# A change to a kernel

A Trainium2 kernel in Tile for eight cores. Each change is traced through the code before it is run; then its result is given, and at the end why.

## The inputs

From the reference program:

~~~python
kernel_name = 'mk_adaln_d1_jaxref_r8_700f6c'
~~~

The reference program's inputs, by name, type and shape, before any split over the cores:

~~~text
L0_attn_hidden_states: bfloat16 [4, 1024, 128]
L0_attn_Wqkv: bfloat16 [384, 128]
L0_attn_bqkv: bfloat16 [384]
L0_attn_Wd: bfloat16 [128, 128]
L0_attn_bd: bfloat16 [128]
L0_ffn_Wq: bfloat16 [512, 128]
L0_ffn_keys: bfloat16 [4, 128, 2, 64]
L0_ffn_down_embed: bfloat16 [2048, 128]
L0_ffn_up_embed: bfloat16 [2048, 128]
L0_ffn_Wg: bfloat16 [512, 128]
L0_ffn_Wu: bfloat16 [512, 128]
L0_ffn_Wd: bfloat16 [128, 512]
L0_c: bfloat16 [4, 128]
L0_wmod: bfloat16 [128, 768]
~~~

## The kernel

This version passes the check below.

~~~python
import math
import numpy as np
import ml_dtypes
import concourse.bass as bass
import concourse.tile as tile
from concourse import mybir
from concourse.kernels.custom_comms.mesh import tile_mesh_allgather_device, tile_mesh_alltoall_device
BF = mybir.dt.bfloat16
F32 = mybir.dt.float32
U32 = mybir.dt.uint32
Alu = mybir.AluOpType
Act = mybir.ActivationFunctionType
AX = mybir.AxisListType
GRP = [list(range(8))]
NF = 15
def input_shard_spec():
    return {}
def _consts():
    cols = {}
    parts = []
    pos = 0
    def put(name, arr):
        nonlocal pos
        a = np.zeros((128, arr.shape[1]), np.float32)
        a[: arr.shape[0]] = arr
        cols[name] = (pos, arr.shape[1])
        parts.append(a)
        pos += arr.shape[1]
    put("ident", np.eye(128))
    loc = np.arange(128) % 32
    put("maskL", (np.arange(32)[None] < loc[:, None]).astype(np.float32))
    put("bones", np.repeat(np.eye(4), 32, 0))
    put("eye32", (np.arange(32)[None] == loc[:, None]).astype(np.float32))
    put("iota", np.tile(np.arange(128, dtype=np.float32)[None], (128, 1)))
    put("oneB", np.stack([(np.arange(128) // 32 == b) for b in range(4)]).astype(np.float32))
    c14 = np.zeros((128, 4))
    c14[14::32, 2:4] = 1.0
    put("c14", c14)
    t = np.arange(1024, dtype=np.float32)
    C, S = np.cos(t), np.sin(t)
    Tq = np.zeros((128, 1024))
    Tk = np.zeros((128, 1024))
    sc = 8.0 ** -0.5
    for hh in range(4):
        o = 32 * hh
        Tq[o : o + 2] = C
        Tq[o + 2 : o + 8] = 1
        Tq[o + 8 : o + 10] = C
        Tq[o + 10] = -S
        Tq[o + 11] = S
        Tq[o + 12] = -S
        Tq[o + 13] = S
        Tk[o : o + 2] = C
        Tk[o + 2 : o + 8] = 1
        Tk[o + 8] = -S
        Tk[o + 9] = S
        Tk[o + 10 : o + 12] = C
        Tk[o + 12] = -S
        Tk[o + 13] = S
        Tk[o + 14] = 1
    put("Tq", Tq * sc)
    put("Tk", Tk)
    cb = np.concatenate(parts, 1)
    qf = list(range(8)) + [0, 1, 1, 0, 1, 0]
    kf = list(range(8)) + [1, 0, 0, 1, 1, 0]
    arr = np.zeros((2, 128, 576), np.float32)
    for half in range(2):
        for g in range(2):
            for hh in range(4):
                head = half * 8 + hh * 2 + g
                for f in range(14):
                    arr[half, head * 8 + qf[f], g * 128 + hh * 32 + f] = 1
                    arr[half, head * 8 + kf[f], 256 + g * 128 + hh * 32 + f] = 1
        for c in range(64):
            arr[half, half * 64 + c, 512 + c] = 1
    bf = ml_dtypes.bfloat16
    return cb.astype(bf), cols, arr.reshape(256, 576).astype(bf)
def kernel(tc, ins, outs):
    nc = tc.nc
    out = outs[0]
    x = ins["L0_attn_hidden_states"]
    cb_np, CC, arr_np = _consts()
    NCB = cb_np.shape[1]
    cbd = nc.inline_tensor(cb_np, name="cbtab")
    arrd = nc.inline_tensor(arr_np, name="arrtab")
    pid = nc.partition_id()
    bidx = pid // 2
    half = pid % 2
    def mm(o, l, r, start=True, stop=True, **k):
        return nc.tensor.matmul(o, l, r, start=start, stop=stop, skip_group_check=True, **k)
    sp_cm = tc.sbuf_pool(name="main", bufs=1)
    sp = sp_cm.__enter__()
    cb = sp.tile([128, NCB], BF, name="cb")
    x_sb = sp.tile([128, 8, 128], BF, name="x_sb")
    arr = sp.tile([128, 576], BF, name="arr")
    wqkv = sp.tile([128, 3, 128], BF, name="wqkv")
    bqkv = sp.tile([128, 3], BF, name="bqkv")
    wmod = sp.tile([128, 768], BF, name="wmod")
    call = sp.tile([4, 128], BF, name="call")
    cown = sp.tile([128, 1], BF, name="cown")
    xres = sp.tile([128, 4, 128], BF, name="xres")
    wd_n = sp.tile([128, 128], BF, name="wd_n")
    bd = sp.tile([1, 128], BF, name="bd")
    wq_n = sp.tile([128, 4, 128], BF, name="wq_n")
    keys_n = sp.tile([128, 4, 128], BF, name="keys_n")
    down_n = sp.tile([128, 16, 128], BF, name="down_n")
    up_n = sp.tile([128, 16, 128], BF, name="up_n")
    wg_n = sp.tile([128, 4, 128], BF, name="wg_n")
    wu_n = sp.tile([128, 4, 128], BF, name="wu_n")
    wdf_n = sp.tile([128, 512], BF, name="wdf_n")
    def C(name, rows=128, a=0, n=None):
        p, w = CC[name]
        return cb[0:rows, p + a : p + a + (w if n is None else n)]
    c0 = CC["Tq"][0]
    nc.sync.dma_start(out=x_sb[:], in_=x[bass.ds(bidx, 1), :, :].rearrange("o (n p) d -> p (o n) d", p=128))
    nc.scalar.dma_start(out=cb[:, 0:c0], in_=cbd[:, 0:c0])
    nc.sync.dma_start(out=arr[:], in_=arrd[bass.ds(half * 128, 128), :])
    nc.scalar.dma_start(out=wqkv[:], in_=ins["L0_attn_Wqkv"].rearrange("(s p) d -> p s d", p=128))
    nc.sync.dma_start(out=cown[:], in_=ins["L0_c"][bass.ds(bidx, 1), :].rearrange("o p -> p o"))
    nc.scalar.dma_start(out=wmod[:], in_=ins["L0_wmod"][:, :])
    nc.sync.dma_start(out=bqkv[:], in_=ins["L0_attn_bqkv"].rearrange("(s p) -> p s", p=128))
    nc.scalar.dma_start(out=cb[:, c0:NCB], in_=cbd[:, c0:NCB])
    nc.sync.dma_start(out=call[:], in_=ins["L0_c"][:, :])
    nc.sync.dma_start(out=wd_n[:], in_=ins["L0_attn_Wd"][:, :])
    nc.sync.dma_start(out=bd[:], in_=ins["L0_attn_bd"].rearrange("(o d) -> o d", o=1))
    for t in range(4):
        nc.gpsimd.dma_start(out=xres[:, t, :], in_=x[:, bass.ds(pid * 32 + 256 * t, 32), :])
    wq = ins["L0_ffn_Wq"].rearrange("(p h n) d -> p n h d", p=2, h=4)
    nc.sync.dma_start(out=wq_n[0:64], in_=wq[0])
    nc.sync.dma_start(out=wq_n[64:128], in_=wq[1])
    nc.sync.dma_start(out=keys_n[:], in_=ins["L0_ffn_keys"].rearrange("h k p n -> k h (p n)"))
    nc.sync.dma_start(out=down_n[:], in_=ins["L0_ffn_down_embed"].rearrange("(a p) d -> p a d", p=128))
    nc.sync.dma_start(out=up_n[:], in_=ins["L0_ffn_up_embed"].rearrange("(a p) d -> p a d", p=128))
    nc.sync.dma_start(out=wg_n[:], in_=ins["L0_ffn_Wg"].rearrange("(a p) d -> p a d", p=128))
    nc.sync.dma_start(out=wu_n[:], in_=ins["L0_ffn_Wu"].rearrange("(a p) d -> p a d", p=128))
    nc.sync.dma_start(out=wdf_n[:], in_=ins["L0_ffn_Wd"][:, :])
    ident = C("ident")
    iota = C("iota")
    hT = sp.tile([128, 1024], BF, name="hT")
    xn = sp.tile([128, 8, 128], BF, name="xn")
    QF = [sp.tile([128, 1024], BF, name=f"QF{g}") for g in range(2)]
    KF = [sp.tile([128, 1024], BF, name=f"KF{g}") for g in range(2)]
    AV = [sp.tile([128, 64], BF, name=f"AV{i}") for i in range(8)]
    Ep = sp.tile([128, 4, 8, 2, 32], BF, name="Ep")
    dInit = sp.tile([128, 8, 72], BF, name="dInit")
    ones = sp.tile([128, 1], BF, name="ones")
    nc.vector.memset(ones[:], 1.0)
    ones1 = sp.tile([1, 128], BF, name="ones1")
    nc.vector.memset(ones1[:], 1.0)
    nhalf = sp.tile([128, 8], F32, name="nhalf")
    nc.gpsimd.memset(nhalf[:], -0.5)
    send = [sp.tile([64, 8, 32], BF, name=f"send{t}") for t in range(4)]
    recv = [sp.tile([64, 8, 32], BF, name=f"recv{t}") for t in range(4)]
    modv = sp.tile([128, 2], F32, name="modv")
    MOD = sp.tile([128, 512], F32, name="MOD")
    wdT = sp.tile([64, 2, 128], BF, name="wdT")
    BIAS = sp.tile([128, 128], F32, name="BIAS")
    rla = tc.sbuf_pool(name="rolla", bufs=2)
    ra = rla.__enter__()
    rl = tc.sbuf_pool(name="roll", bufs=2)
    rp = rl.__enter__()
    fl3 = lambda t: t.rearrange("p a b -> p (a b)")
    def silu_small(dst, src, shape, tagn):
        th = sp.tile(shape, F32, name="th" + tagn)
        nc.scalar.activation(th[:], src, Act.Tanh, scale=0.5)
        nc.vector.tensor_scalar(th[:], th[:], 1.0, 0.5, Alu.add, Alu.mult)
        nc.vector.tensor_tensor(dst, th[:], src, Alu.mult)
    pcm = tc.psum_pool(name="ps", bufs=1)
    pp = pcm.__enter__()
    NS, NW = 3, 2
    def S(nm="S", shape=(128, 512), dt=F32):
        return pp.tile(list(shape), dt, name=nm, tag="S", bufs=NS)
    def TF(nm="TF", shape=(128, 8, 64), dt=F32):
        return pp.tile(list(shape), dt, name=nm, tag="TF")
    def TU(nm="TU", shape=(128, 8, 32), dt=F32):
        return pp.tile(list(shape), dt, name=nm, tag="TU")
    def RAt(nm="RA", shape=(128, 128), dt=F32):
        return pp.tile(list(shape), dt, name=nm, tag="RA")
    def Wt(nm="w", shape=(128, 512), dt=F32, tail=False):
        return pp.tile(list(shape), dt, name=nm, tag="w", bufs=NW)
    scown = sp.tile([128, 1], BF, name="scown")
    st = sp.tile([128, 8, 6], F32, name="st")
    mv = sp.tile([128, 8, 2], F32, name="mv")
    rstd = sp.tile([128, 8], F32, name="rstd")
    WA = sp.tile([128, 576], BF, name="WA")
    BA = sp.tile([128, 4], F32, name="BA")
    prod = sp.tile([128, 2, 512], BF, name="prod")
    dE = sp.tile([128, 8, 8], F32, name="dE")
    Vs = sp.tile([128, 64, 8], F32, name="Vs")
    gate = {}
    def stats(c):
        ns = range(c * 4, c * 4 + 4)
        for n in ns:
            nc.vector.bn_stats(st[:, n, :], x_sb[:, n, :])
        for n in ns:
            nc.vector.bn_aggr(mv[:, n, :], st[:, n, :])
        r = slice(c * 4, c * 4 + 4)
        nc.vector.tensor_scalar(rstd[:, r], mv[:, r, 1], 1e-5, None, Alu.add)
        gate["pool"] = nc.gpsimd.tensor_tensor(rstd[:, r], rstd[:, r], nhalf[:, r], Alu.pow)
    stats(0)
    silu_small(scown[:], cown[:], [128, 1], "a")
    mps = TU("mps", (128, 2))
    mm(mps[:, 0:1], wmod[:, 0:128], scown[:])
    mm(mps[:, 1:2], wmod[:, 128:256], scown[:], start=False)
    nc.vector.tensor_copy(modv[:, 0:1], mps[:, 0:1])
    nc.vector.tensor_scalar(modv[:, 1:2], mps[:, 1:2], 1.0, None, Alu.add)
    wps = Wt("wps")
    mm(wps[:, 0:256], wqkv[:, 0, :], arr[:, 0:256])
    mm(wps[:, 256:512], wqkv[:, 1, :], arr[:, 256:512], start=False)
    nc.scalar.copy(WA[:, 0:512], wps[:])
    wps2 = Wt("wps2")
    mm(wps2[:, 0:64], wqkv[:, 2, :], arr[:, 512:576])
    nc.scalar.copy(WA[:, 512:576], wps2[:, 0:64])
    bps = RAt("bps")
    for o in range(4):
        mm(bps[:, o : o + 1], arr[:, o * 128 : o * 128 + 128], bqkv[:, o // 2 : o // 2 + 1], start=(o == 0))
    nc.vector.tensor_tensor(BA[:], bps[:, 0:4], C("c14"), Alu.add)
    stats(1)
    def lnorm(c):
        tp = S("tp", (128, 512), BF)
        for n in range(c * 4, c * 4 + 4):
            gate["dve"] = nc.vector.tensor_scalar(xn[:, n, :], x_sb[:, n, :], mv[:, n, 0:1], rstd[:, n : n + 1], Alu.subtract, Alu.mult)
            gate["pe"] = nc.tensor.transpose(tp[:, (n % 4) * 128 : (n % 4) * 128 + 128], xn[:, n, :], ident)
        gate["act"] = nc.scalar.activation(hT[:, c * 512 : c * 512 + 512], tp[:], Act.Identity, bias=modv[:, 0:1], scale=modv[:, 1:2])
    def feats(c):
        cs = slice(c * 512, c * 512 + 512)
        for g in range(2):
            for a, (F, T) in enumerate(((QF, "Tq"), (KF, "Tk"))):
                o = a * 2 + g
                fp = S("fp")
                mm(fp[:], WA[:, o * 128 : o * 128 + 128], hT[:, cs])
                if a == 0:
                    nc.vector.scalar_tensor_tensor(F[g][:, cs], fp[:], BA[:, o : o + 1], C(T)[:, cs], Alu.add, Alu.mult)
                else:
                    fa = rp.tile([128, 512], BF, name="fa")
                    nc.scalar.activation(fa[:], fp[:], Act.Identity, bias=BA[:, o : o + 1])
                    nc.vector.tensor_tensor(F[g][:, cs], fa[:], C(T)[:, cs], Alu.mult)
    def diagv(c):
        vp = Wt("vp", (128, 4, 64))
        for n in range(4):
            mm(vp[:, n, :], hT[:, (c * 4 + n) * 128 : (c * 4 + n) * 128 + 128], WA[:, 512:576], start=(n == 0))
        dg = Wt("dg", (128, 32))
        for g in range(2):
            cs = slice(c * 512, c * 512 + 512)
            nc.vector.tensor_tensor(prod[:, g, :], QF[g][:, cs], KF[g][:, cs], Alu.mult)
            for i in range(4):
                k = i * 128
                mm(dg[:, i * 8 + g : i * 8 + 8 : 2], prod[:, g, k : k + 128], C("bones"), start=(g == 0 and i == 0))
        r = slice(c * 4, c * 4 + 4)
        nc.scalar.activation(fl3(dE[:, r, :]), dg[:], Act.Exp)
        nc.scalar.copy(fl3(Vs[:, c * 32 : c * 32 + 32, :]), fl3(vp[:]))
        nc.vector.tensor_tensor(
            dInit[:, r, 0:64].rearrange("p i (h c) -> p i h c", c=8),
            Vs[:, c * 32 : c * 32 + 32, :].rearrange("p (i h) c -> p i h c", i=4),
            dE[:, r, :].unsqueeze(3).to_broadcast([128, 4, 8, 8]),
            Alu.mult,
        )
    def packed(c):
        for hh in range(4):
            ep = S("ep", (128, 8, 32))
            r = slice(32 * hh, 32 * hh + NF)
            for i in range(4):
                for g in range(2):
                    for s in range(4):
                        sl = slice((c * 4 + i) * 128 + 32 * s, (c * 4 + i) * 128 + 32 * s + 32)
                        mm(ep[32 * s : 32 * s + 32, i * 2 + g, :], QF[g][r, sl], KF[g][r, sl], start=(i == 0 and g == 0))
            nc.scalar.activation(Ep[:, hh, c * 4 : c * 4 + 4].rearrange("p b c d -> p (b c d)"), fl3(ep[:]), Act.Exp)
    def scores(i):
        ET = ra.tile([128, i + 1, 8, 128], BF, name=f"ET{i}", tag=f"ET{i % 4}", bufs=1)
        qs = slice(i * 128, i * 128 + 128)
        for j0 in range(0, i + 1, 4):
            nj = min(4, i + 1 - j0)
            for pr in range(4):
                g, hp = pr // 2, pr % 2
                s2 = [S("s_"), S("s_")]
                for jj in range(nj):
                    for h2 in range(2):
                        hh = hp * 2 + h2
                        r = slice(32 * hh, 32 * hh + NF)
                        js = slice((j0 + jj) * 128, (j0 + jj) * 128 + 128)
                        mm(s2[h2][:, jj * 128 : jj * 128 + 128], KF[g][r, js], QF[g][r, qs], start=(jj == 0))
                for h2 in range(2):
                    h = (hp * 2 + h2) * 2 + g
                    nc.scalar.activation(ET[:, j0 : j0 + nj, h, :], s2[h2][:, 0 : nj * 128].rearrange("p (j q) -> p j q", q=128), Act.Exp)
        return ET
    def tphase(i, ET):
        EpL = ra.tile([128, 4, 2, 32], BF, name="EpL")
        nc.vector.tensor_tensor(
            EpL[:], Ep[:, :, i, :, :], C("maskL").unsqueeze(1).to_broadcast([128, 8, 32]).rearrange("p (a b) d -> p a b d", a=4), Alu.mult
        )
        dZ = ra.tile([128, 8], F32, name="dZ")
        nc.vector.reduce_sum(dZ[:], EpL[:].rearrange("p a b d -> p (a b) d"), axis=AX.X)
        nc.vector.tensor_tensor(dInit[:, i, 64:72], dZ[:], dE[:, i, :], Alu.add)
        Z = TU("Z", (128, 8))
        mm(Z[:], ident, dInit[:, i, 64:72])
        for j in range(i):
            for h in range(8):
                mm(Z[:, h : h + 1], ET[:, j, h, :], ones[:, 0:1], start=False)
        for s in range(1, 4):
            for h in range(8):
                mm(Z[32 * s : 32 * s + 32, h : h + 1], ET[0 : 32 * s, i, h, 32 * s : 32 * s + 32], ones[0 : 32 * s, 0:1], start=False)
        Zi = ra.tile([128, 8], F32, name="Zi", bufs=3)
        nc.vector.reciprocal(Zi[:], Z[:])
        F = ra.tile([128, 8, 32], BF, name="F0")
        FT = ra.tile([128, 8, 32], BF, name="FT0")
        nc.vector.tensor_tensor(F[:], EpL[:].rearrange("p a b d -> p (a b) d"), Zi[:].unsqueeze(2).to_broadcast([128, 8, 32]), Alu.mult)
        nc.vector.transpose(fl3(FT[:]), fl3(F[:]))
        TT = ra.tile([128, 8, 32], BF, name="T1")
        nc.vector.tensor_tensor(TT[:], FT[:], C("eye32").unsqueeze(1).to_broadcast([128, 8, 32]), Alu.add)
        fap = lambda h, r: F[r, h, :]
        ftap = lambda h, r: FT[r, h, :]
        for k in range(1, 6):
            if k < 5:
                tf = TF()
                for h in range(8):
                    for s in range(4):
                        r = slice(32 * s, 32 * s + 32)
                        mm(tf[r, h, 0:32], ftap(h, r), fap(h, r), start=(h == 0))
                        if k < 4:
                            mm(tf[r, h, 32:64], fap(h, r), ftap(h, r), start=False)
            if k > 1:
                tu = TU()
                for h in range(8):
                    for s in range(4):
                        r = slice(32 * s, 32 * s + 32)
                        mm(tu[r, h, :], fap(h, r), TT[r, h, :], start=(h == 0))
                TN = ra.tile([128, 8, 32], BF, name=f"T{k}", bufs=3 if k == 5 else 2)
                nc.vector.tensor_tensor(TN[:], tu[:], TT[:], Alu.add)
                TT = TN
            if k < 5:
                w = 64 if k < 4 else 32
                FN = ra.tile([128, 8, w], BF, name=f"F{k}")
                nc.scalar.copy(FN[:], tf[:, :, 0:w])
                fap = lambda h, r, FN=FN: FN[r, h, 0:32]
                ftap = lambda h, r, FN=FN: FN[r, h, 32:64]
        return TT, Zi
    def chain(i, ET, TT, Zi):
        RA = RAt("RA", (128, 256))
        mm(RA[:, 0:64], ident, dInit[:, i, 0:64])
        for j in range(i):
            for h in range(8):
                mm(RA[:, h * 8 : h * 8 + 8], ET[:, j, h, :], AV[j][:, h * 8 : h * 8 + 8], start=False)
        for s in range(4):
            r = slice(32 * s, 32 * s + 32)
            if s:
                for h in range(8):
                    mm(RA[r, h * 8 : h * 8 + 8], ET[0 : 32 * s, i, h, 32 * s : 32 * s + 32], AV[i][0 : 32 * s, h * 8 : h * 8 + 8], start=False)
            R = ra.tile([128, 64], BF, name="R")
            nc.vector.tensor_tensor(
                R[r, :].rearrange("p (h c) -> p h c", c=8),
                RA[r, 0:64].rearrange("p (h c) -> p h c", c=8),
                Zi[r, :].unsqueeze(2).to_broadcast([32, 8, 8]),
                Alu.mult,
            )
            for h in range(8):
                mm(RA[r, 64 + h * 8 : 72 + h * 8], TT[r, h, :], R[r, h * 8 : h * 8 + 8], start=(h == 0))
            nc.vector.tensor_copy(AV[i][r, :], RA[r, 64:128])
        mm(RA[0:64, 128:256], AV[i][:], ident)
        nc.vector.tensor_copy(fl3(send[i // 2][:, (i % 2) * 4 : (i % 2) * 4 + 4, :]), RA[0:64, 128:256])
        if i % 2 == 1:
            tile_mesh_alltoall_device(tc, recv[i // 2][:], send[i // 2][:], replica_groups=GRP)
    lnorm(0)
    feats(0)
    lnorm(1)
    packed(0)
    ET = {0: scores(0)}
    diagv(0)
    TP = {0: tphase(0, ET[0])}
    feats(1)
    ET[1] = scores(1)
    TP[1] = tphase(1, ET[1])
    packed(1)
    diagv(1)
    ET[2] = scores(2)
    for i in range(8):
        chain(i, ET[i], *TP[i])
        if i + 3 < 8:
            ET[i + 3] = scores(i + 3)
        if i + 2 < 8:
            TP[i + 2] = tphase(i + 2, ET[i + 2])
    with tc.issue_after(gate["dve"].ins), tc.issue_after(gate["act"].ins), tc.issue_after(gate["pool"].ins), tc.issue_after(gate["pe"].ins):
        sc4 = sp.tile([4, 128], F32, name="sc4")
        silu_small(sc4[:], call[:], [4, 128], "b")
        sc3 = sp.tile([4, 3, 128], BF, name="sc3")
        scr = sp.tile([4, 128], F32, name="scr")
        nc.vector.tensor_copy(sc3[:, 0, :], sc4[:])
        nc.vector.tensor_tensor(scr[:], sc4[:], sc3[:, 0, :], Alu.subtract)
        nc.vector.tensor_copy(sc3[:, 1, :], scr[:])
        nc.vector.tensor_tensor(scr[:], scr[:], sc3[:, 1, :], Alu.subtract)
        nc.vector.tensor_copy(sc3[:, 2, :], scr[:])
        tq = Wt("tq", (128, 3, 4), BF)
        for n in range(3):
            nc.tensor.transpose(tq[:, n, :], sc3[:, n, :], ident[0:4, 0:4])
        scT = sp.tile([128, 3, 4], BF, name="scT")
        nc.vector.tensor_copy(scT[:], tq[:])
        mods = sp.tile([4, 768], F32, name="mods")
        for c, (lo, hi) in enumerate(((0, 512), (512, 768))):
            m4 = Wt("m4")
            for n in range(3):
                mm(m4[0:4, 0 : hi - lo], scT[:, n, :], wmod[:, lo:hi], start=(n == 0), stop=(n == 2))
            nc.scalar.copy(mods[:, lo:hi], m4[0:4, 0 : hi - lo])
        mexp = sp.tile([4, 512], F32, name="mexp")
        mabs = sp.tile([4, 128], F32, name="mabs")
        sgn = sp.tile([4, 128], F32, name="sgn")
        for src, dst in ((256, 0), (640, 384)):
            nc.scalar.activation(mabs[:], mods[:, src : src + 128], Act.Abs)
            nc.gpsimd.tensor_scalar(sgn[:], mods[:, src : src + 128], 0.0, 2.0, Alu.is_ge, Alu.mult)
            nc.gpsimd.tensor_scalar(sgn[:], sgn[:], -1.0, None, Alu.add)
            nc.gpsimd.tensor_scalar(mabs[:], mabs[:], 0.25, None, Alu.max)
            nc.gpsimd.tensor_tensor(mexp[:, dst : dst + 128], sgn[:], mabs[:], Alu.mult)
        nc.gpsimd.tensor_copy(mexp[:, 128:256], mods[:, 384:512])
        nc.gpsimd.tensor_scalar(mexp[:, 256:384], mods[:, 512:640], 1.0, None, Alu.add)
        oneB = sp.tile([4, 128], F32, name="oneB")
        nc.gpsimd.tensor_copy(oneB[:], C("oneB", 4))
        me = Wt("me")
        mm(me[:], oneB[:], mexp[:])
        nc.scalar.copy(MOD[:], me[:])
        gaT, sbT, cbT, gbT = (MOD[:, k * 128 : k * 128 + 128] for k in range(4))
        keysT = sp.tile([128, 4, 128], BF, name="keysT")
        downT = sp.tile([128, 16, 128], BF, name="downT")
        wgT = sp.tile([128, 4, 128], BF, name="wgT")
        wuT = sp.tile([128, 4, 128], BF, name="wuT")
        wdfT = sp.tile([128, 4, 128], BF, name="wdfT")
        wdfull = sp.tile([128, 128], BF, name="wdfull")
        def tgrp(dst, srcs):
            t1 = Wt("t1", (128, 1024), BF)
            for n, sr in enumerate(srcs):
                nc.tensor.transpose(t1[:, n * 128 : n * 128 + 128], sr, ident)
            nc.scalar.copy(dst, t1[:, 0 : len(srcs) * 128])
        for a in range(4):
            tgrp(fl3(downT[:, a * 4 : a * 4 + 4, :]), [down_n[:, a * 4 + n, :] for n in range(4)])
        tgrp(fl3(keysT[:]), [keys_n[:, n, :] for n in range(4)])
        tgrp(fl3(wgT[:]), [wg_n[:, n, :] for n in range(4)])
        tgrp(fl3(wuT[:]), [wu_n[:, n, :] for n in range(4)])
        tgrp(fl3(wdfT[:]), [wdf_n[:, n * 128 : n * 128 + 128] for n in range(4)])
        t1 = Wt("t1", (128, 1024), BF)
        nc.tensor.transpose(t1[:, 0:128], wd_n[:], ident)
        nc.tensor.transpose(t1[0:64, 128:256], wd_n[:, 0:64], ident)
        nc.tensor.transpose(t1[0:64, 256:384], wd_n[:, 64:128], ident)
        nc.scalar.copy(wdfull[:], t1[:, 0:128])
        nc.scalar.copy(fl3(wdT[:]), t1[0:64, 128:384])
        Wc = sp.tile([128, 1024], BF, name="Wc")
        for p in range(2):
            wcp = Wt("wcp")
            for h in range(4):
                r = slice(64 * p, 64 * p + 64)
                mm(wcp[:, h * 128 : h * 128 + 128], wq_n[r, h, :], keysT[r, h, :], start=(h == 0))
            nc.scalar.copy(Wc[:, p * 512 : p * 512 + 512], wcp[:])
        bvb = sp.tile([128, 128], BF, name="bvb")
        nc.gpsimd.tensor_copy(bvb[:], bqkv[:, 2:3].to_broadcast([128, 128]))
        bp = Wt("bp")
        mm(bp[:, 0:128], bvb[:], wdfull[:], stop=False)
        mm(bp[:, 0:128], ones1[:], bd[:], start=False)
        nc.vector.tensor_tensor(BIAS[:], bp[:, 0:128], gaT, Alu.mult)
        xb = sp.tile([128, 4, 128], F32, name="xb")
        nc.gpsimd.tensor_tensor(xb[:], xres[:], BIAS[:].unsqueeze(1).to_broadcast([128, 4, 128]), Alu.add)
        iotaY = sp.tile([128, 128, 32], BF, name="iotaY")
        nc.gpsimd.tensor_copy(iotaY[:], iota.unsqueeze(2).to_broadcast([128, 128, 32]))
    def ffn(t):
        W = (lambda *a, **k: Wt(*a, **k)) if t < 3 else S
        xo = rp.tile([128, 128], F32, name="xo")
        rc = rp.tile([64, 2, 128], BF, name="rc")
        nc.gpsimd.tensor_copy(rc[:].rearrange("p h (b u) -> p h b u", u=32), recv[t][:].rearrange("p (b h) u -> p h b u", h=2))
        ap_ = W("ap_")
        for hf in range(2):
            mm(ap_[:, 0:128], rc[:, hf, :], wdT[:, hf, :], start=(hf == 0), stop=(hf == 1))
        nc.vector.tensor_tensor(xo[:], ap_[:, 0:128], gaT, Alu.mult)
        nc.vector.tensor_tensor(xo[:], xo[:], xb[:, t, :], Alu.add)
        st2 = rp.tile([128, 6], F32, name="st2")
        mv2 = rp.tile([128, 2], F32, name="mv2")
        rs2 = rp.tile([128, 1], F32, name="rs2")
        nc.vector.bn_stats(st2[:], xo[:])
        nc.vector.bn_aggr(mv2[:], st2[:])
        nc.vector.tensor_scalar(rs2[:], mv2[:, 1:2], 1e-5, None, Alu.add)
        nc.gpsimd.tensor_tensor(rs2[:], rs2[:], nhalf[:, 0:1], Alu.pow)
        hn = rp.tile([128, 128], F32, name="hn")
        nc.vector.tensor_scalar(hn[:], xo[:], mv2[:, 0:1], rs2[:], Alu.subtract, Alu.mult)
        nc.vector.tensor_tensor(hn[:], hn[:], cbT, Alu.mult)
        hb = rp.tile([128, 128], BF, name="hb")
        nc.vector.tensor_tensor(hb[:], hn[:], sbT, Alu.add)
        tps = W("tps", (128, 128), BF)
        nc.tensor.transpose(tps[:], hb[:], ident)
        h2 = rp.tile([128, 128], BF, name="h2")
        nc.vector.tensor_copy(h2[:], tps[:])
        vx = rp.tile([128, 8, 8], F32, name="vx")
        vi = rp.tile([128, 8, 8], U32, name="vi")
        for p in range(2):
            sim = W("sim")
            mm(sim[:], h2[:], Wc[:, p * 512 : p * 512 + 512])
            for q in range(4):
                nc.vector.max(vx[:, p * 4 + q, :], sim[:, q * 128 : q * 128 + 128])
            for q in range(4):
                nc.vector.max_index(vi[:, p * 4 + q, :], vx[:, p * 4 + q, :], sim[:, q * 128 : q * 128 + 128])
        vf = rp.tile([128, 8, 8], F32, name="vf")
        nc.gpsimd.tensor_copy(vf[:], vi[:])
        cand = rp.tile([128, 4, 8, 8], F32, name="cand")
        nc.vector.tensor_tensor(
            cand[:], vx[:, 0:4, :].unsqueeze(3).to_broadcast([128, 4, 8, 8]), vx[:, 4:8, :].unsqueeze(2).to_broadcast([128, 4, 8, 8]), Alu.add
        )
        top = rp.tile([128, 4, 8], F32, name="top")
        pk = rp.tile([128, 4, 8], U32, name="pk")
        for h in range(4):
            nc.vector.max(top[:, h, :], cand[:, h].rearrange("p a b -> p (a b)"))
        for h in range(4):
            nc.vector.max_index(pk[:, h, :], top[:, h, :], cand[:, h].rearrange("p a b -> p (a b)"))
        ij = rp.tile([128, 2, 32], U32, name="ij")
        pkf = pk[:].rearrange("p a b -> p (a b)")
        nc.vector.tensor_scalar(ij[:, 0], pkf, 3, None, Alu.logical_shift_right)
        nc.vector.tensor_scalar(ij[:, 1], pkf, 7, None, Alu.bitwise_and)
        ijf = rp.tile([128, 2, 32], F32, name="ijf")
        nc.gpsimd.tensor_copy(ijf[:], ij[:])
        oh = rp.tile([128, 64, 8], F32, name="oh")
        nc.vector.tensor_tensor(
            oh[:], fl3(ijf[:]).unsqueeze(2).to_broadcast([128, 64, 8]), iota[:, 0:8].unsqueeze(1).to_broadcast([128, 64, 8]), Alu.is_equal
        )
        nc.gpsimd.tensor_tensor(
            oh[:].rearrange("p (a k) i -> p a k i", a=8),
            oh[:].rearrange("p (a k) i -> p a k i", a=8),
            vf[:].unsqueeze(2).to_broadcast([128, 8, 8, 8]),
            Alu.mult,
        )
        pe = rp.tile([128, 4, 8], F32, name="pe")
        nc.vector.tensor_tensor(pe[:], top[:], top[:, :, 0:1].to_broadcast([128, 4, 8]), Alu.subtract)
        nc.scalar.activation(pe[:], pe[:], Act.Exp)
        ps = rp.tile([128, 4], F32, name="psm")
        nc.vector.reduce_sum(ps[:], pe[:], axis=AX.X)
        nc.vector.reciprocal(ps[:], ps[:])
        VV = rp.tile([128, 3, 4, 8], BF, name="VV")
        nc.vector.tensor_tensor(VV[:, 2], pe[:], ps[:].unsqueeze(2).to_broadcast([128, 4, 8]), Alu.mult)
        ixy = rp.tile([128, 2, 32], F32, name="ixy")
        nc.vector.reduce_sum(fl3(ixy[:]), oh[:], axis=AX.X)
        big = rp.tile([128, 32], F32, name="big")
        nc.vector.tensor_scalar(big[:], ixy[:, 0], 16.0, 127.0, Alu.is_ge, Alu.mult)
        vfl = VV[:].rearrange("p a b c -> p a (b c)")
        nc.vector.tensor_tensor(vfl[:, 1], big[:], ixy[:, 1], Alu.max)
        nc.vector.tensor_scalar(vfl[:, 0], ixy[:, 0], 15.0, None, Alu.min)
        vt = W("vt")
        for t4 in range(4):
            for v in range(3):
                mm(vt[32 * t4 : 32 * t4 + 32, v * 32 : v * 32 + 32], vfl[:, v], ident[:, 32 * t4 : 32 * t4 + 32], start=(v == 0))
        vts = rp.tile([128, 3, 32], BF, name="vts")
        nc.vector.tensor_copy(fl3(vts[:]), vt[:, 0:96])
        X = rp.tile([128, 16, 32], BF, name="X")
        nc.vector.tensor_tensor(X[:], iotaY[:, 0:16, :], vts[:, 0].unsqueeze(1).to_broadcast([128, 16, 32]), Alu.is_equal)
        nc.vector.tensor_tensor(X[:], X[:], vts[:, 2].unsqueeze(1).to_broadcast([128, 16, 32]), Alu.mult)
        Y = rp.tile([128, 128, 32], BF, name="Y", bufs=1)
        for c in range(4):
            cs = slice(c * 32, c * 32 + 32)
            nc.vector.tensor_tensor(Y[:, cs, :], iotaY[:, cs, :], vts[:, 1].unsqueeze(1).to_broadcast([128, 32, 32]), Alu.is_equal)
        SW = rp.tile([128, 128, 16], BF, name="SW")
        for a in range(4):
            w_ = W("w_")
            for n in range(4):
                mm(w_[:, n * 128 : n * 128 + 128], downT[:, a * 4 + n, :], h2[:], start=(n == 0))
            nc.scalar.activation(SW[:, :, a * 4 : a * 4 + 4].rearrange("p t x -> p x t"), w_[:].rearrange("p (b t) -> p b t", t=128), Act.Silu)
        mg = W("mg")
        for n in range(4):
            mm(mg[:, n * 128 : n * 128 + 128], wgT[:, n, :], h2[:], start=(n == 0))
        sgt = rp.tile([128, 512], F32, name="sgt", bufs=1)
        nc.scalar.activation(sgt[:], mg[:], Act.Silu)
        mu = W("mu")
        for n in range(4):
            mm(mu[:, n * 128 : n * 128 + 128], wuT[:, n, :], h2[:], start=(n == 0))
        am = rp.tile([128, 4, 128], BF, name="am")
        nc.vector.tensor_tensor(fl3(am[:]), sgt[:], mu[:], Alu.mult)
        Q = rp.tile([128, 16, 128], BF, name="Q", bufs=1)
        for t4 in range(4):
            r = slice(32 * t4, 32 * t4 + 32)
            G = W("G", (128, 32, 16))
            for q in range(32):
                mm(G[:, q, :], Y[r, :, q], X[r, :, q], start=(q == 0))
            nc.vector.tensor_tensor(Q[:, :, r].rearrange("p x t -> p t x"), G[:], SW[:, r, :], Alu.mult)
        o_ = W("o_")
        for n in range(4):
            mm(o_[:, 0:128], am[:, n, :], wdfT[:, n, :], start=(n == 0), stop=False)
        for n in range(16):
            mm(o_[:, 0:128], Q[:, n, :], up_n[:, n, :], start=False, stop=(n == 15))
        fo = rp.tile([128, 128], F32, name="fo")
        nc.vector.tensor_tensor(fo[:], o_[:, 0:128], gbT, Alu.mult)
        ob = rp.tile([128, 128], BF, name="ob")
        nc.vector.tensor_tensor(ob[:], fo[:], xo[:], Alu.add)
        every = sp.tile([128, 8, 128], BF, name=f"every{t}")
        tile_mesh_allgather_device(tc, every[:], ob[:], "R p f -> S p R f", replica_groups=GRP)
        for b in range(4):
            nc.sync.dma_start(out=out[b, 256 * t : 256 * t + 256, :].rearrange("(r u) d -> u r d", u=32), in_=every[32 * b : 32 * b + 32, :, :])
    for t in range(4):
        ffn(t)
    for cm in (pcm, rl, rla, sp_cm):
        cm.__exit__(None, None, None)
~~~

## The check

Each version is built for the chip and then run in the instruction-level simulator with its race detector on. The run must end, and the outputs must be finite and agree with the reference within bounds. A version can fail by a data race, a semaphore race, a deadlock, NaN or inf, wrong values, a read of memory that it has not written, or a refusal by the build. The simulator fills memory that was never written with NaN and refuses most reads of bytes that still belong to an earlier tile. Tile gives a tile its slot at its first write; tiles of one tag take their slots in the order in which the code first writes them, while other ready work may be reordered; a deadlock over slots is found when the kernel is built. The race detector takes semaphore waits and drains, with what follows from them, as order. Queue order serves between TensorE's matmuls and transposes, except in the row-tile case below; on another engine it does not order a compute instruction's write after an earlier compute instruction's read, whatever the distance. It also counts as data races, when nothing orders them, two engines on one PSUM bank and 32-partition quadrant, reads included; two matmuls from different row tiles of one tiling mode into one bank and quadrant; and two Pool instructions in which different Q7 cores both read or both write the same 16 partitions, the cores being counted from each operand's start partition. A wait on an engine's compute instruction covers its earlier compute instructions. Most reads of SBUF or PSUM bytes last written under another tensor's name are refused, padding included.

## Change 1, to the kernel above

~~~diff
--- before.py
+++ after.py
@@ -91,7 +91,6 @@
     sp_cm = tc.sbuf_pool(name="main", bufs=1)
     sp = sp_cm.__enter__()
     cb = sp.tile([128, NCB], BF, name="cb")
-    x_sb = sp.tile([128, 8, 128], BF, name="x_sb")
     arr = sp.tile([128, 576], BF, name="arr")
     wqkv = sp.tile([128, 3, 128], BF, name="wqkv")
     bqkv = sp.tile([128, 3], BF, name="bqkv")
@@ -101,13 +100,16 @@
     xres = sp.tile([128, 4, 128], BF, name="xres")
     wd_n = sp.tile([128, 128], BF, name="wd_n")
     bd = sp.tile([1, 128], BF, name="bd")
-    wq_n = sp.tile([128, 4, 128], BF, name="wq_n")
-    keys_n = sp.tile([128, 4, 128], BF, name="keys_n")
-    down_n = sp.tile([128, 16, 128], BF, name="down_n")
+    rla = tc.sbuf_pool(name="rolla", bufs=2)
+    ra = rla.__enter__()
+    rl = tc.sbuf_pool(name="roll", bufs=2)
+    rp = rl.__enter__()
+    x_sb = rp.tile([128, 8, 128], BF, name="x_sb", tag="SW")
+    xn = rp.tile([128, 8, 128], BF, name="xn", tag="SW")
+    down_n = rp.tile([128, 16, 128], BF, name="down_n", tag="Q", bufs=1)
+    stg = rp.tile([128, 32, 128], BF, name="stg", tag="Y", bufs=1)
+    wq_n, keys_n, wg_n, wu_n, wdf_n = (stg[:, 4 * k : 4 * k + 4, :] for k in range(5))
     up_n = sp.tile([128, 16, 128], BF, name="up_n")
-    wg_n = sp.tile([128, 4, 128], BF, name="wg_n")
-    wu_n = sp.tile([128, 4, 128], BF, name="wu_n")
-    wdf_n = sp.tile([128, 512], BF, name="wdf_n")
     def C(name, rows=128, a=0, n=None):
         p, w = CC[name]
         return cb[0:rows, p + a : p + a + (w if n is None else n)]
@@ -128,18 +130,20 @@
     wq = ins["L0_ffn_Wq"].rearrange("(p h n) d -> p n h d", p=2, h=4)
     nc.sync.dma_start(out=wq_n[0:64], in_=wq[0])
     nc.sync.dma_start(out=wq_n[64:128], in_=wq[1])
-    nc.sync.dma_start(out=keys_n[:], in_=ins["L0_ffn_keys"].rearrange("h k p n -> k h (p n)"))
+    nc.sync.dma_start(out=keys_n, in_=ins["L0_ffn_keys"].rearrange("h k p n -> k h (p n)"))
     nc.sync.dma_start(out=down_n[:], in_=ins["L0_ffn_down_embed"].rearrange("(a p) d -> p a d", p=128))
     nc.sync.dma_start(out=up_n[:], in_=ins["L0_ffn_up_embed"].rearrange("(a p) d -> p a d", p=128))
-    nc.sync.dma_start(out=wg_n[:], in_=ins["L0_ffn_Wg"].rearrange("(a p) d -> p a d", p=128))
-    nc.sync.dma_start(out=wu_n[:], in_=ins["L0_ffn_Wu"].rearrange("(a p) d -> p a d", p=128))
-    nc.sync.dma_start(out=wdf_n[:], in_=ins["L0_ffn_Wd"][:, :])
+    nc.sync.dma_start(out=wg_n, in_=ins["L0_ffn_Wg"].rearrange("(a p) d -> p a d", p=128))
+    nc.sync.dma_start(out=wu_n, in_=ins["L0_ffn_Wu"].rearrange("(a p) d -> p a d", p=128))
+    nc.sync.dma_start(out=wdf_n, in_=ins["L0_ffn_Wd"].rearrange("d (n k) -> d n k", k=128))
     ident = C("ident")
     iota = C("iota")
     hT = sp.tile([128, 1024], BF, name="hT")
-    xn = sp.tile([128, 8, 128], BF, name="xn")
     QF = [sp.tile([128, 1024], BF, name=f"QF{g}") for g in range(2)]
     KF = [sp.tile([128, 1024], BF, name=f"KF{g}") for g in range(2)]
+    KZ = sp.tile([128, 8, 1024], BF, name="KZ")
+    nc.vector.memset(KZ[:, 0:4, :], 0.0)
+    nc.vector.memset(KZ[:, 4:8, :], 0.0)
     AV = [sp.tile([128, 64], BF, name=f"AV{i}") for i in range(8)]
     Ep = sp.tile([128, 4, 8, 2, 32], BF, name="Ep")
     dInit = sp.tile([128, 8, 72], BF, name="dInit")
@@ -155,10 +159,6 @@
     MOD = sp.tile([128, 512], F32, name="MOD")
     wdT = sp.tile([64, 2, 128], BF, name="wdT")
     BIAS = sp.tile([128, 128], F32, name="BIAS")
-    rla = tc.sbuf_pool(name="rolla", bufs=2)
-    ra = rla.__enter__()
-    rl = tc.sbuf_pool(name="roll", bufs=2)
-    rp = rl.__enter__()
     fl3 = lambda t: t.rearrange("p a b -> p (a b)")
     def silu_small(dst, src, shape, tagn):
         th = sp.tile(shape, F32, name="th" + tagn)
@@ -235,6 +235,9 @@
                     fa = rp.tile([128, 512], BF, name="fa")
                     nc.scalar.activation(fa[:], fp[:], Act.Identity, bias=BA[:, o : o + 1])
                     nc.vector.tensor_tensor(F[g][:, cs], fa[:], C(T)[:, cs], Alu.mult)
+                    for hh in range(4):
+                        r = slice(32 * hh, 32 * hh + 32)
+                        (nc.gpsimd if hh % 2 else nc.vector).tensor_copy(KZ[r, hh * 2 + g, cs], KF[g][r, cs])
     def diagv(c):
         vp = Wt("vp", (128, 4, 64))
         for n in range(4):
@@ -270,18 +273,12 @@
         qs = slice(i * 128, i * 128 + 128)
         for j0 in range(0, i + 1, 4):
             nj = min(4, i + 1 - j0)
-            for pr in range(4):
-                g, hp = pr // 2, pr % 2
-                s2 = [S("s_"), S("s_")]
+            for h in range(8):
+                s_ = S("s_")
                 for jj in range(nj):
-                    for h2 in range(2):
-                        hh = hp * 2 + h2
-                        r = slice(32 * hh, 32 * hh + NF)
-                        js = slice((j0 + jj) * 128, (j0 + jj) * 128 + 128)
-                        mm(s2[h2][:, jj * 128 : jj * 128 + 128], KF[g][r, js], QF[g][r, qs], start=(jj == 0))
-                for h2 in range(2):
-                    h = (hp * 2 + h2) * 2 + g
-                    nc.scalar.activation(ET[:, j0 : j0 + nj, h, :], s2[h2][:, 0 : nj * 128].rearrange("p (j q) -> p j q", q=128), Act.Exp)
+                    js = slice((j0 + jj) * 128, (j0 + jj) * 128 + 128)
+                    mm(s_[:, jj * 128 : jj * 128 + 128], KZ[:, h, js], QF[h % 2][:, qs], start=(jj == 0))
+                nc.scalar.activation(ET[:, j0 : j0 + nj, h, :], s_[:, 0 : nj * 128].rearrange("p (j q) -> p j q", q=128), Act.Exp)
         return ET
     def tphase(i, ET):
         EpL = ra.tile([128, 4, 2, 32], BF, name="EpL")
@@ -305,34 +302,33 @@
         FT = ra.tile([128, 8, 32], BF, name="FT0")
         nc.vector.tensor_tensor(F[:], EpL[:].rearrange("p a b d -> p (a b) d"), Zi[:].unsqueeze(2).to_broadcast([128, 8, 32]), Alu.mult)
         nc.vector.transpose(fl3(FT[:]), fl3(F[:]))
-        TT = ra.tile([128, 8, 32], BF, name="T1")
-        nc.vector.tensor_tensor(TT[:], FT[:], C("eye32").unsqueeze(1).to_broadcast([128, 8, 32]), Alu.add)
-        fap = lambda h, r: F[r, h, :]
-        ftap = lambda h, r: FT[r, h, :]
+        FTT = ra.tile([128, 8, 64], BF, name="FTT1")
+        nc.vector.tensor_tensor(FTT[:, :, 32:64], FT[:], C("eye32").unsqueeze(1).to_broadcast([128, 8, 32]), Alu.add)
+        NT, cur = FT, F
         for k in range(1, 6):
+            lo, hi = (0 if k < 4 else 32), (32 if k == 1 else 64)
+            pa = TF()
+            pb = TU() if k < 5 else None
+            for h in range(8):
+                for s in range(4):
+                    r = slice(32 * s, 32 * s + 32)
+                    rhs = NT[r, h, :] if k == 1 else FTT[r, h, lo:hi]
+                    mm(pa[r, h, lo:hi], cur[r, h, :], rhs, start=(h == 0))
+                    if k < 5:
+                        mm(pb[r, h, :], NT[r, h, :] if k == 1 else FTT[r, h, 0:32], cur[r, h, :], start=(h == 0))
             if k < 5:
-                tf = TF()
-                for h in range(8):
-                    for s in range(4):
-                        r = slice(32 * s, 32 * s + 32)
-                        mm(tf[r, h, 0:32], ftap(h, r), fap(h, r), start=(h == 0))
-                        if k < 4:
-                            mm(tf[r, h, 32:64], fap(h, r), ftap(h, r), start=False)
+                nxt = ra.tile([128, 8, 32], BF, name=f"F{k}")
+                nc.scalar.copy(nxt[:], pb[:])
+            if k == 5:
+                TT = ra.tile([128, 8, 32], BF, name="T5", bufs=3)
+                nc.vector.tensor_tensor(TT[:], pa[:, :, 32:64], FTT[:, :, 32:64], Alu.add)
+                break
+            new = ra.tile([128, 8, 64], BF, name=f"FTT{k + 1}") if k > 1 else FTT
+            if k < 4:
+                nc.scalar.copy(new[:, :, 0:32], pa[:, :, 0:32])
             if k > 1:
-                tu = TU()
-                for h in range(8):
-                    for s in range(4):
-                        r = slice(32 * s, 32 * s + 32)
-                        mm(tu[r, h, :], fap(h, r), TT[r, h, :], start=(h == 0))
-                TN = ra.tile([128, 8, 32], BF, name=f"T{k}", bufs=3 if k == 5 else 2)
-                nc.vector.tensor_tensor(TN[:], tu[:], TT[:], Alu.add)
-                TT = TN
-            if k < 5:
-                w = 64 if k < 4 else 32
-                FN = ra.tile([128, 8, w], BF, name=f"F{k}")
-                nc.scalar.copy(FN[:], tf[:, :, 0:w])
-                fap = lambda h, r, FN=FN: FN[r, h, 0:32]
-                ftap = lambda h, r, FN=FN: FN[r, h, 32:64]
+                nc.vector.tensor_tensor(new[:, :, 32:64], pa[:, :, 32:64], FTT[:, :, 32:64], Alu.add)
+            FTT, cur = new, nxt
         return TT, Zi
     def chain(i, ET, TT, Zi):
         RA = RAt("RA", (128, 256))
@@ -432,7 +428,7 @@
         tgrp(fl3(keysT[:]), [keys_n[:, n, :] for n in range(4)])
         tgrp(fl3(wgT[:]), [wg_n[:, n, :] for n in range(4)])
         tgrp(fl3(wuT[:]), [wu_n[:, n, :] for n in range(4)])
-        tgrp(fl3(wdfT[:]), [wdf_n[:, n * 128 : n * 128 + 128] for n in range(4)])
+        tgrp(fl3(wdfT[:]), [wdf_n[:, n, :] for n in range(4)])
         t1 = Wt("t1", (128, 1024), BF)
         nc.tensor.transpose(t1[:, 0:128], wd_n[:], ident)
         nc.tensor.transpose(t1[0:64, 128:256], wd_n[:, 0:64], ident)
@@ -579,7 +575,7 @@
         nc.vector.tensor_tensor(fo[:], o_[:, 0:128], gbT, Alu.mult)
         ob = rp.tile([128, 128], BF, name="ob")
         nc.vector.tensor_tensor(ob[:], fo[:], xo[:], Alu.add)
-        every = sp.tile([128, 8, 128], BF, name=f"every{t}")
+        every = rp.tile([128, 8, 128], BF, name="every")
         tile_mesh_allgather_device(tc, every[:], ob[:], "R p f -> S p R f", replica_groups=GRP)
         for b in range(4):
             nc.sync.dma_start(out=out[b, 256 * t : 256 * t + 256, :].rearrange("(r u) d -> u r d", u=32), in_=every[32 * b : 32 * b + 32, :, :])
~~~

### Trace

1. The diff, in order.
 - `x_sb` and `xn` move to pool `rp`, tag "SW". `down_n` goes to tag "Q" with bufs=1.
 - Five weights become slices of `stg`, tag "Y" with bufs=1. Pools `rla` and `rl` open earlier.
 - Weight DMAs now target those slices, and `wdf_n` becomes 3-D.
 - `KZ` [128,8,1024] is added, with two VectorE memsets.
 - `feats` copies 32-partition blocks of `KF` into `KZ`, on VectorE for even hh and GpSimd for odd hh.
 - `scores` uses K=128 matmuls, one "S" tile per head.
 - `tphase` is restructured around `FTT`, `pa` (TF) and `pb` (TU).
 - `wdf_n[:, n, :]` replaces a column slice.
 - `every` moves to `rp` with two slots.

2. Tags. "SW" has two slots of max(2048, 4096) = 4096 B. First writes run `x_sb` (DMA), `xn` (lnorm(0)), then SW of ffn(0) and SW of ffn(1). The last readers of `x_sb` and `xn` are in lnorm(1), far ahead of ffn. "Q" holds `down_n` (16·128·2 = 4096 B), read last by the `downT` transposes. "Y" holds `stg` (32·128·2 = 8192 B, equal to Y), read last by the `Wc` matmuls. All those readers stand before `ffn(0)` and need nothing from Q or Y, so no slot cycle forms.

3. Are all bytes of `stg` that are read also written? Slices 0..4 cover columns 0:20, and each has its DMA; `wq_n` is filled by two halves, 0:64 and 64:128. Columns 20:32 are never read. For `wdf_n`, "d (n k) -> d n k" puts block n at `[:, n, :]`, which is what the transposes take. Closed.

4. Space.
 - Removed from `sp`: 2048 + 2048 + 5·1024 + 4096 + 4·2048 = 21504 B.
 - Added: KZ 16384, `every` 2·2048 = 4096.
 - Old T1..T4 and F1..F4 took 4096 + 6144 + 1024 = 11264. New F1..F4 (4096) and FTT1,3,4,5 (8192) take 12288, which is +1024.
 - Sum added: 21504. The net is zero, so the passing version's fit carries over.

5. `tphase` algebra, with out = lhsT.T @ rhs.
 - k=1: lo=0, hi=32. `pa` = F^T F^T = (F²)^T and `pb` = F·F = F². `new` is FTT itself, so FTT = [(F²)^T, I+F^T].
 - k=2: `pa[0:32]` = (F⁴)^T, `pa[32:64]` = (F²)^T T, `pb` = F⁴.
 - k=4: lo=32 and only the T half is written into FTT5. `pb` uses FTT4[0:32], which k=3 wrote.
 - k=5: reads only FTT5[32:64] and `cur` = F^16.
 This matches the old product, and the unwritten half of FTT5 is never read.

6. PSUM flags. `start=(h == 0)` fires once per quadrant s in `pa` and in `pb`, before other heads write; later columns find clear bits and overwrite, as the Trainium skill's PSUM page states for trn2. `pa` is 8·64·4 = 2048 B and `pb` 1024 B, in different banks. Row tile s writes only quadrant s, so two row tiles never meet in one bank and quadrant.

7. Can ScalarE and VectorE read one bank of `pa` at once? At k=2, `nc.scalar.copy(new[:, :, 0:32], pa[:, :, 0:32])` and the VectorE add on `pa[:, :, 32:64]` touch the same bank. They belong to one tensor, and Tile serialises same-bank pairs of two engines within a tensor. Closed.

8. `scores`: `KZ[:, h, js]` against `QF[h % 2][:, qs]`. Head h = 2·hh+g has KF[g] rows 32hh..32hh+31 in slot h and zeros elsewhere. Rows 15..31 of a KF block are zero through Tk. QF is finite on all rows, so the foreign rows contribute 0. The ET index h agrees with the old (hp·2+h2)·2+g. The memsets cover all 8 slots before the copies; feats(0) supplies columns 0:512 for scores(0), feats(1) the rest. Values agree.

9. The copies: `(nc.gpsimd if hh % 2 else nc.vector).tensor_copy(KZ[r, hh * 2 + g, cs], KF[g][r, cs])`. The operands are SBUF, bf16 and single-source, so they are legal. GpSimd gets hh=1 (start 32) and hh=3 (start 96). By the check's counting from each operand's start, cores 0 and 1 serve 32..63 for hh=1 and 96..127 for hh=3. Every printed GpSimd operand of the earlier version starts at partition 0, so there core 2 serves 32..47.

10. Does another Pool instruction touch those partitions with other cores, unordered? The neighbour ahead is stats(1)'s `nc.gpsimd.tensor_tensor(rstd[:, r], rstd[:, r], nhalf[:, r], Alu.pow)` on 128 partitions. It reads and writes 32..47 with core 2 and 96..111 with core 6. The first feats(0) copy reads and writes 32..47 with core 0. The Trainium skill's GPSIMD page says consecutive Pool instructions are not a barrier between Q7 cores, so the queue gives no order.

11. Is there a wait that orders them anyway? The copy waits on VectorE's KF write and on the KZ memset. That write follows `fa`, `fp`, `hT[0:512]` and `xn` 0..3, which need only the pow of stats(0). The first consumer of stats(1)'s pow is lnorm(1), written after feats(0). No printed line makes feats(0)'s first copy wait for it. Bytes do not overlap, so a tracker that goes by overlapping bytes alone has no reason to add a wait.

12. More of the same kind: `nc.gpsimd.tensor_copy(iotaY[:], ...)` and the `bvb` copy cover 128 partitions, read only early loads, and get a NoSync edge to `gate["pool"]`. Either may land beside the feats(1) copies. The rule names "both read or both write the same 16 partitions", reads included, so it is not tied to equal bytes; whether the builder adds a wait of its own is not printed.

13. `every` with two slots: ffn(2) reuses the slot of ffn(0) after its four output DMAs, through the tile release. Closed.

14. Weighing: algebra, slots, space and PSUM close. What remains is the partition-offset Pool copies beside full-width Pool instructions, where different Q7 cores serve 32..63 and 96..127 with only queue order between them. The forecast is a data race, with the doubt that the rule may require shared bytes or that the builder orders such pairs.

Verdict before the run: it fails with a data race (chance of passing: 42 in 100).

### Result

The version passed the check.

## Why change 1 passed

A near version was refused by the build:

~~~text
ValueError: Not enough space for pool "roll" with 48.5 kb per partition, max_allocated=0 in MemoryType.SB. There was 46.34375 kb per partition left
Pool allocated at kernel.py:118
~~~

From that version to this one:

~~~diff
--- before.py
+++ after.py
@@ -92,5 +92,4 @@
     sp = sp_cm.__enter__()
     cb = sp.tile([128, NCB], BF, name="cb")
-    x_sb = sp.tile([128, 8, 128], BF, name="x_sb")
     arr = sp.tile([128, 576], BF, name="arr")
     wqkv = sp.tile([128, 3, 128], BF, name="wqkv")
@@ -106,4 +105,6 @@
     rl = tc.sbuf_pool(name="roll", bufs=2)
     rp = rl.__enter__()
+    x_sb = rp.tile([128, 8, 128], BF, name="x_sb", tag="SW")
+    xn = rp.tile([128, 8, 128], BF, name="xn", tag="SW")
     down_n = rp.tile([128, 16, 128], BF, name="down_n", tag="Q", bufs=1)
     stg = rp.tile([128, 32, 128], BF, name="stg", tag="Y", bufs=1)
@@ -139,5 +140,4 @@
     iota = C("iota")
     hT = sp.tile([128, 1024], BF, name="hT")
-    xn = sp.tile([128, 8, 128], BF, name="xn")
     QF = [sp.tile([128, 1024], BF, name=f"QF{g}") for g in range(2)]
     KF = [sp.tile([128, 1024], BF, name=f"KF{g}") for g in range(2)]
~~~

The tightest place is SBUF space. The near version was refused because pool "roll" asked for 48.5 KiB with 46.34375 KiB left, 2.15625 KiB short. The lines that differ move `x_sb` and `xn` out of pool "main". Each is 8·128·2 = 2048 B per partition, so "main" gives back 4 KiB, leaving about 50.34375 KiB, 1.84375 KiB more than "roll" needs.

"roll" does not grow, because `x_sb = rp.tile([128, 8, 128], BF, name="x_sb", tag="SW")` and its `xn` twin reuse a tag that already owns two slots, each sized by `SW` at 128·16·2 = 4096 B. The rule is that tiles of one tag share `bufs` slots sized to the largest.

The sharing is safe in time. The slots go first to `x_sb`, then `xn`, then the `SW` of ffn(0) and ffn(1). The last readers of both tiles are in lnorm(1), and they need nothing from ffn. So no slot cycle forms, and the tile release orders the rewrite.

On a chip. No chip run of this version is shown, and a pass in the simulator leaves that open.

The trace in hindsight. Step 10 is right about the cores and about queue order. The forecast went wrong in steps 11 and 14, which took the lack of a wait in the printed lines for a lack of order. The pow touches `rstd` and `nhalf`, while the copies touch `KF` and `KZ`, but the check names Pool pairs by cores and partitions, so disjoint bytes alone do not clear the pair. The Trainium skill's GPSIMD page describes stale reads of what another core wrote in the preceding Pool instruction, and what the copies read from `KF` was written by VectorE. Whether a wait ordered the pair or the detector also asks for shared bytes is not shown by this run.

Step 11 also assumed that code order fixes VectorE's order: if lnorm(1)'s `tensor_scalar` is placed before the `KF` write, its wait on stats(1)'s pow also covers the copy. Step 12 says only that `bvb` and `iotaY` may land beside the feats(1) copies; it did not look at the Pool instructions written before them in the same block, such as those on `sgn`, whose waits may also cover the copies.

Step 4's sum is right: 21504 B removed and 21504 B added. It did not name the `x_sb` and `xn` move as the part that decides the fit.

To carry over. When staging tiles move into a rolling pool's tag, check that they fit the slot size the tag already has and that their last readers need nothing from the later tenants. Before calling Pool copies at another start partition a race, follow the waits that each copy takes through the other engines and see whether one of them can already cover the other Pool instruction.
